# A change to a kernel

A Trainium2 kernel in raw Bass. Each change is traced through the code before it is run; then its result is given, and at the end why.

## The inputs

From the reference program:

~~~python
kernel_name = 'mk_xattn_ffn_d1_seqx_r8_4cdfe2'
~~~

The reference program's inputs, by name, type and shape:

~~~text
x: float32 [8, 128, 128]
ctx_1024: float32 [8, 128, 128]
L0_xattn_igate_w: float32 [8, 384]
L0_xattn_igate_b: float32 [8]
L0_xattn_fgate_w: float32 [8, 384]
L0_xattn_fgate_b: float32 [8]
L0_xattn_ln_scale: float32 [128]
L0_ffn_expert_tokens: float32 [8, 128]
L0_ffn_W1: float32 [8, 128, 512]
L0_ffn_b1: float32 [8, 512]
L0_ffn_W2: float32 [8, 512, 512]
L0_ffn_b2: float32 [8, 512]
L0_ffn_W3: float32 [8, 512, 128]
L0_ffn_b3: float32 [8, 128]
~~~

## The kernel

This version passes the check below. Parts that the changes do not touch are left out, as marked.

~~~python
from contextlib import ExitStack
import numpy as np
import concourse.bass as bass
from concourse import mybir
F32 = mybir.dt.float32
F32R = mybir.dt.float32r
BF16 = mybir.dt.bfloat16
F16 = mybir.dt.float16
I32 = mybir.dt.int32
U32 = mybir.dt.uint32
ALU = mybir.AluOpType
ACT = mybir.ActivationFunctionType
AX = mybir.AxisListType
B, S, D = 8, 128, 128
NH = 8
DH = D // NH
BH = B * NH
NE = 8
HID = 512
MC = HID // 128
T = B * S
EPS_NORMALIZER = 1e-6
EPS_LN = 1e-5
NEG = -1e38
MAIN = 320
CHUNKS = 9
GAP = 64
PLACES = CHUNKS * 128
REST = 256
PAD = 128
NC = NE * CHUNKS
WCOLS = HID + MC * HID + MC * D
def build(nc, x, ctx, igw, igb, fgw, fgb, lns, et, W1, b1, W2, b2, W3, b3, out, main=MAIN):
    es = ExitStack()
    with es:
        def sb(name, shape, dt=F32):
            return es.enter_context(nc.sbuf_tensor(name, shape, dt))
        def sem(name):
            return es.enter_context(nc.semaphore(name))
        xnd = nc.dram_tensor("xn_rows", (T + PAD, D), F32, kind="Internal").ap()
        wraw = sb("wraw", [128, NE, WCOLS])
        whi = [sb("whi0", [128, WCOLS], F32R)]
        wlo = [sb("wlo0", [128, WCOLS], F32R)]
        identf = sb("identf", [128, 128])
        identb = sb("identb", [128, 128], BF16)
        negb = sb("negb", [128, 128], BF16)
        trib = sb("trib", [128, 128], BF16)
        onesb = sb("onesb", [128, 128], BF16)
        iota = sb("iota", [128, 128])
        iotab = sb("iotab", [128, 128], F16)
        hmask = sb("hmask", [128, NH])
        minus_half = sb("minus_half", [128, NH])
        tokval = sb("tokval", [128, B])
        padval = sb("padval", [128, 1])
        ebase = sb("ebase", [128, NE])
        zrow = sb("zrow", [128, D])
        ones64 = sb("ones64", [BH, S])
        onecol = sb("onecol", [128, 1])
        sm = sb("sm", [128, 128])
        smt = sb("smt", [128, 128])
        gbias = sb("gbias", [128, 1])
        lnsb = sb("lnsb", [128, D])
        ohk = sb("ohk", [128, 2, B, NE])
        maskb = sb("maskb", [128, B, NE], BF16)
        prefb = sb("prefb", [128, B + 1, NE], BF16)
        top = sb("top", [128, 2, 8])
        topi = sb("topi", [128, 2, 8], U32)
        topf = sb("topf", [128, 2, 2])
        place = sb("place", [128, BH])
        placed = sb("placed", [128, 2, B, NE])
        sl = sb("sl", [128, 2 * B])
        sli = sb("sli", [128, 2 * B], I32)
        ci = sb("ci", [128, 2 * B], I32)
        ri = sb("ri", [128, 2 * B], I32)
        cf = sb("cf", [128, 2 * B])
        rf = sb("rf", [128, 2 * B])
        padterm = sb("padterm", [128, NC])
        ids = sb("ids", [128, NC], U32)
        cntf = sb("cntf", [128, 1])
        cnti = sb("cnti", [128, 1], I32)
        attn = ExitStack()
        def at(name, shape, dt=F32):
            return attn.enter_context(nc.sbuf_tensor(name, shape, dt))
        xs = at("xs", [128, B, D])
        cs_in = at("cs_in", [128, B, D])
        qn = at("qn", [128, B, D])
        qT = at("qT", [128, B, S])
        cT = at("cT", [128, B, S])
        v1 = at("v1", [128, B, NH, DH + 1])
        st1 = at("st1", [128, B, 6])
        mv1 = at("mv1", [128, B, 2])
        ve1 = at("ve1", [128, B])
        rs1 = at("rs1", [128, B])
# ... lines 94 to 105 left out
        LT = at("LT", [18, B, S], F32R)
        RH = at("RH", [18, 2, NH, S], F32R)
# ... lines 108 to 129 left out
        wq = mark.enter_context(nc.sbuf_tensor("wq", [128, B * (BH * 2 + NH)], F32))
        wc = mark.enter_context(nc.sbuf_tensor("wc", [128, B * (BH * 2 + NH)], F32))
# ... lines 132 to 137 left out
        xg = sb("xg", [128, 2, 3, D])
        xhi = sb("xhi", [128, MAIN], F32R)
        xlo = sb("xlo", [128, MAIN], F32R)
        g1 = sb("g1", [128, MC, MAIN])
        g1h = sb("g1h", [128, MC, MAIN], F32R)
        g1l = sb("g1l", [128, MC, MAIN], F32R)
        g2 = sb("g2", [128, MC, MAIN])
        g2h = sb("g2h", [128, MC, MAIN], F32R)
        g2l = sb("g2l", [128, MC, MAIN], F32R)
        yT = sb("yT", [128, MAIN])
        ys = sb("ys", [128, 2, 3, D])
        bank = [es.enter_context(nc.psum_tensor(f"bank{i}", [128, 512], F32)) for i in range(8)]
        names = """
        x_in0 x_in1 ctx_in0 ctx_in1 small_in ctx_small w_in0 w_in1 w_in2 w_in3 w_in4 w_in5 w_in6 w_in7
        const_zero const_done iota_done ve1_done rs1_done st1_done mv1_done qn_done sm_T smt_done
        qT_ps cT_ps qT_done cT_done wq_zero wpad_done v1_done gates_ps
        fgt_done nabs_done expn_done softplus_done logf_done lsum_done u_done cm_done mld_done nm_done em_done
        hi_done parts_done rows_in emT_ps max_in0 max_in1 emT_done delta_done rh_done lt_ones
        qbd_done qk_ps arg_ps dec_done cw_done pv_ps den1_done den_done den2_done rden_done hn_done st2_done mv2_done
        ve2_done rs2_done hl_done x2_done st3_done mv3_done ve3_done rs3_done xn_done xnT_ps xnT_done score_ps
        top_done topi_done topf_done oh_done mask_done pref_done rank_ps ge_done place_done base_done placed_done
        sl_done sli_done split_done splitf_done oha_done lists_ps padterm_done ids_done cnt_done cnti_done
        xn_out x2_out gathered0 gathered1 whi_done wlo_done xT_ps xhi_done xlo_done l1_ps gelu1_done g1h_done g1l_done
        l2_ps gelu2_done g2h_done g2l_done l3_ps yT_done y_ps ys_done added
        """.split()
        sm_ = {n: sem(n) for n in names}
        class Sems:
            pass
        s = Sems()
        s.__dict__.update(sm_)
        x_in = [s.x_in0, s.x_in1]
        ctx_in = [s.ctx_in0, s.ctx_in1]
        max_in = [s.max_in0, s.max_in1]
        gathered = [s.gathered0, s.gathered1]
        w_in = [sm_[f"w_in{e}"] for e in range(NE)]
        def wcol(w, p, layer, k, m):
            at_ = {1: 0, 2: HID, 3: HID + MC * HID}[layer]
            width = D if layer == 3 else HID
            c = at_ + k * width + m * 128
            return w[p][:, c:c + 128]
        def qk_bank(b, half):
            return bank[(2 * b + half) % 3]
        arg_bank = bank[3:5]
        pv_bank = bank[5:7]
        misc = bank[7]
        block = es.enter_context(nc.Block())
        @block.sync
        def _(sp):
            half = B // 2
            for i in range(2):
                sp.dma_start(xs[:, i * half:(i + 1) * half, :],
                             x[i * half:(i + 1) * half].rearrange("b s d -> s b d")).then_inc(x_in[i], 16)
                sp.dma_start(cs_in[:, i * half:(i + 1) * half, :],
                             ctx[i * half:(i + 1) * half].rearrange("b s d -> s b d")).then_inc(ctx_in[i], 16)
            for e in range(NE):
                sp.dma_start(wraw[:, e, 0:HID], W1[e]).then_inc(w_in[e], 16)
                sp.dma_start(wraw[:, e, HID:HID + MC * HID].rearrange("p (k n) -> p k n", k=MC),
                             W2[e].rearrange("(k p) n -> p k n", p=128)).then_inc(w_in[e], 16)
                sp.dma_start(wraw[:, e, HID + MC * HID:].rearrange("p (k n) -> p k n", k=MC),
                             W3[e].rearrange("(k p) n -> p k n", p=128)).then_inc(w_in[e], 16)
            sp.wait_ge(s.const_zero, 13)
            sp.dma_start(xnd[T:T + PAD, :], zrow[:]).then_inc(s.xn_out, 16)
            sp.dma_start(out[T:T + PAD, :], zrow[:]).then_inc(s.x2_out, 16)
            for b in range(B):
                sp.wait_ge(s.x2_done, b + 1)
                sp.dma_start(out[b * S:(b + 1) * S, :], x2[:, b, :]).then_inc(s.x2_out, 16)
                sp.wait_ge(s.xn_done, b + 1)
                sp.dma_start(xnd[b * S:(b + 1) * S, :], xn[:, b, :]).then_inc(s.xn_out, 16)
        @block.gpsimd
        def _(pool):
            g = nc.gpsimd
            g.memset(wq[:], 0.0).then_inc(s.wq_zero, 1)
            g.memset(wc[:], 0.0).then_inc(s.wq_zero, 1)
            g.memset(identf[:], 0.0).then_inc(s.const_zero, 1)
            g.memset(hmask[:], 0.25).then_inc(s.const_zero, 1)
            g.memset(minus_half[:], -0.5).then_inc(s.const_zero, 1)
# ... lines 214 to 217 left out
            g.memset(delta[:], 0.0).then_inc(s.const_zero, 1)
            g.memset(zrow[:], 0.0).then_inc(s.const_zero, 1)
            g.memset(ones64[:], 1.0).then_inc(s.const_zero, 1)
            g.memset(onecol[:], 1.0).then_inc(s.const_zero, 1)
            g.memset(prefb[:, 0, :], 0.0).then_inc(s.const_zero, 1)
            g.memset(v1[:, :, :, DH:DH + 1], 1.0).then_inc(s.const_zero, 1)
            g.memset(LT[:].bitcast(F32), 1.0).then_inc(s.lt_ones, 1)
            pool.wait_ge(s.const_zero, 13)
            g.affine_select(out=identf[:], in_=identf[:], compare_op=ALU.not_equal, fill=1.0, base=0,
                            pattern=[[-1, 128]], channel_multiplier=1).then_inc(s.const_done, 1)
            g.affine_select(out=identb[:], in_=identb[:], compare_op=ALU.not_equal, fill=1.0, base=0,
                            pattern=[[-1, 128]], channel_multiplier=1).then_inc(s.const_done, 1)
            g.affine_select(out=negb[:], in_=negb[:], compare_op=ALU.is_gt, fill=0.0, base=0,
                            pattern=[[-1, 128]], channel_multiplier=1).then_inc(s.const_done, 1)
            g.affine_select(out=trib[:], in_=trib[:], compare_op=ALU.is_gt, fill=0.0, base=0,
                            pattern=[[1, 128]], channel_multiplier=-1).then_inc(s.const_done, 1)
            g.affine_select(out=hmask[:], in_=hmask[:], compare_op=ALU.is_ge, fill=0.0, base=0,
                            pattern=[[-DH, NH]], channel_multiplier=1).then_inc(s.const_done, 1)
            pool.wait_ge(s.const_done, 5)
            g.affine_select(out=hmask[:], in_=hmask[:], compare_op=ALU.is_ge, fill=0.0, base=DH - 1,
                            pattern=[[DH, NH]], channel_multiplier=-1).then_inc(s.const_done, 1)
            g.affine_select(out=delta[:], in_=delta[:], compare_op=ALU.not_equal, fill=1.0, base=0,
                            pattern=[[-1, NH]], channel_multiplier=1).then_inc(s.const_done, 1)
            pool.wait_ge(s.const_done, 7)
            g.affine_select(out=delta[:], in_=delta[:], compare_op=ALU.not_equal, fill=1.0, base=-NH,
                            pattern=[[-1, NH]], channel_multiplier=1).then_inc(s.delta_done, 1)
            g.iota(iota[:], pattern=[[1, 128]], base=0, channel_multiplier=0,
                   allow_small_or_imprecise_dtypes=True).then_inc(s.iota_done, 1)
            g.iota(iotab[:], pattern=[[1, 128]], base=0, channel_multiplier=0,
                   allow_small_or_imprecise_dtypes=True).then_inc(s.iota_done, 1)
            g.iota(tokval[:], pattern=[[S, B]], base=-2 * T, channel_multiplier=1,
                   allow_small_or_imprecise_dtypes=True).then_inc(s.iota_done, 1)
            g.iota(padval[:], pattern=[[1, 1]], base=-T, channel_multiplier=1,
                   allow_small_or_imprecise_dtypes=True).then_inc(s.iota_done, 1)
            g.iota(ebase[:], pattern=[[PLACES, NE]], base=0, channel_multiplier=0,
                   allow_small_or_imprecise_dtypes=True).then_inc(s.iota_done, 1)
            pool.wait_ge(ctx_in[0], 16)
            pool.wait_ge(ctx_in[1], 16)
            g.tensor_copy(v1[:, :, :, 0:DH], cs_in[:].rearrange("p b (h c) -> p b h c", c=DH)).then_inc(s.v1_done, 1)
            pool.wait_ge(s.ve1_done, 1)
            g.tensor_tensor(rs1[:], ve1[:], minus_half[:], ALU.pow).then_inc(s.rs1_done, 1)
            def make_qbd(b):
                if b >= 2:
                    pool.wait_ge(s.qk_ps, b - 1)
                g.tensor_tensor(qbd[:, b % 2, :, :], qT[:, b:b + 1, :].to_broadcast([128, NH, S]),
                                hmask[:].unsqueeze(2).to_broadcast([128, NH, S]), ALU.mult).then_inc(s.qbd_done, 1)
            pool.wait_ge(s.qT_done, 2)
            make_qbd(0)
            make_qbd(1)
            for i in range(B + 3):
                if 2 <= i < B:
                    make_qbd(i)
                if 0 <= i - 1 < B:
                    b = i - 1
                    pool.wait_ge(s.ve2_done, b + 1)
                    g.tensor_tensor(rs2[:, b:b + 1], ve2[:, b:b + 1], minus_half[:, 0:1], ALU.pow)\
                        .then_inc(s.rs2_done, 1)
                if 0 <= i - 2 < B:
                    b = i - 2
                    pool.wait_ge(s.ve3_done, b + 1)
                    g.tensor_tensor(rs3[:, b:b + 1], ve3[:, b:b + 1], minus_half[:, 0:1], ALU.pow)\
                        .then_inc(s.rs3_done, 1)
            def gather(e):
                if e >= 2:
                    pool.wait_ge(s.xT_ps, e - 1)
                for c in range(3):
                    n = min(128, MAIN - 128 * c)
                    col = CHUNKS * e + c
                    g.indirect_dma_start(out=xg[0:n, e % 2, c, :], out_offset=None, in_=xnd,
                                         in_offset=bass.IndirectOffsetOnAxis(ap=ids[0:n, col:col + 1], axis=0))\
                        .then_inc(gathered[e % 2], 16)
            def weights_lo(e):
                pool.wait_ge(s.whi_done, e + 1)
                g.tensor_tensor(wlo[e % 2][:], wraw[:, e, :], whi[e % 2][:].bitcast(F32), ALU.subtract)\
                    .then_inc(s.wlo_done, 1)
            def scatter(e):
                pool.wait_ge(s.ys_done, e + 1)
                if e >= 1:
                    pool.wait_ge(s.added, 48 * e)
                for c in range(3):
                    n = min(128, MAIN - 128 * c)
                    col = CHUNKS * e + c
                    g.indirect_dma_start(out=out, out_offset=bass.IndirectOffsetOnAxis(ap=ids[0:n, col:col + 1], axis=0),
                                         in_=ys[0:n, e % 2, c, :], in_offset=None, compute_op=ALU.add)\
                        .then_inc(s.added, 16)
            weights_lo(0)
            pool.wait_ge(s.ids_done, 1)
            pool.wait_ge(s.xn_out, 16 * (B + 1))
            pool.wait_ge(s.x2_out, 16 * (B + 1))
            gather(0)
            gather(1)
            weights_lo(1)
            for e in range(NE):
                if e >= 1 and e + 1 < NE:
                    gather(e + 1)
                    weights_lo(e + 1)
                if e >= 1:
                    scatter(e - 1)
            scatter(NE - 1)
            pool.wait_ge(s.added, 48 * NE)
        @block.scalar
        def _(act):
            a = nc.scalar
            for i, (src, rows) in enumerate(((b1.rearrange("e (m p) -> (e m) p", p=128), NE * MC),
                                             (b2.rearrange("e (m p) -> (e m) p", p=128), NE * MC),
                                             (b3, NE), (et, NE))):
                lo = (0, 32, 64, 72)[i]
                act.dma_start(sm[lo:lo + rows, :], src).then_inc(s.small_in, 16)
            for c in range(3):
                act.dma_start(sm[80 + 8 * c:88 + 8 * c, :], igw[:, c * D:(c + 1) * D]).then_inc(s.small_in, 16)
                act.dma_start(sm[104 + 8 * c:112 + 8 * c, :], fgw[:, c * D:(c + 1) * D]).then_inc(s.small_in, 16)
            for b in range(B):
                act.dma_start(gbias[NH * b:NH * b + NH, :], igb.rearrange("(h o) -> h o", o=1)).then_inc(s.small_in, 16)
                act.dma_start(gbias[BH + NH * b:BH + NH * b + NH, :], fgb.rearrange("(h o) -> h o", o=1))\
                    .then_inc(s.small_in, 16)
            act.dma_start(lnsb[:], lns.partition_broadcast(128)).then_inc(s.small_in, 16)
            act.wait_ge(s.delta_done, 1)
            a.activation(RH[:], delta[:].unsqueeze(1).unsqueeze(3).to_broadcast([18, 2, NH, S]), ACT.Copy).then_inc(s.rh_done, 1)
            act.wait_ge(s.qT_ps, 4)
            a.activation(qT[:, 0:4, :], arg_bank[0][:].rearrange("p (b t) -> p b t", t=S), ACT.Copy).then_inc(s.qT_done, 1)
            act.wait_ge(s.qT_ps, 8)
            a.activation(qT[:, 4:8, :], arg_bank[1][:].rearrange("p (b t) -> p b t", t=S), ACT.Copy).then_inc(s.qT_done, 1)
            act.wait_ge(s.nabs_done, 1)
            a.activation(expn[:], nabs[:], ACT.Exp).then_inc(s.expn_done, 1)
            act.wait_ge(s.expn_done, 1)
            a.activation(nabs[:], expn[:], ACT.Ln, bias=onecol[0:BH, :]).then_inc(s.softplus_done, 1)
            act.wait_ge(s.mld_done, 1)
            a.activation(em[:], mld[:], ACT.Exp, scale=-1.0).then_inc(s.em_done, 1)
            act.wait_ge(s.parts_done, 2)
            act.wait_ge(s.lt_ones, 1)
            act.wait_ge(s.rh_done, 1)
            for b in range(B):
                for q in range(2):
                    act.dma_start(LT[NH * q:NH * q + NH, b, :].bitcast(F32), parts[NH * b:NH * b + NH, q, :].bitcast(F32)).then_inc(s.rows_in, 16)
            def max_rows(b):
                for q in range(2):
                    act.dma_start(RH[2 * NH + q:2 * NH + q + 1, b % 2, :, :].bitcast(F32), parts[NH * b:NH * b + NH, 2 + q, :].bitcast(F32))\
                        .then_inc(max_in[b % 2], 16)
            max_rows(0)
            max_rows(1)
            act.wait_ge(s.emT_ps, 1)
            a.activation(emT[:], misc[:, 0:BH], ACT.Copy).then_inc(s.emT_done, 1)
            for i in range(B + 3):
                if i < B:
                    b = i
                    if b >= 2:
                        act.wait_ge(s.pv_ps, b - 1)
                    for half in range(2):
                        act.wait_ge(s.arg_ps, 2 * b + half + 1)
                        a.activation(dec[:, b % 2, half * 4:half * 4 + 4, :],
                                     arg_bank[half][:].rearrange("p (h t) -> p h t", t=S), ACT.Exp).then_inc(s.dec_done, 1)
                    if b + 2 < B:
                        max_rows(b + 2)
                if 0 <= i - 3 < B:
                    b = i - 3
                    act.wait_ge(s.xnT_ps, b + 1)
                    a.activation(xnT[:, b % 2, :], misc[:, 0:S], ACT.Copy).then_inc(s.xnT_done, 1)
            def weights_hi(e):
                act.wait_ge(w_in[e], 48)
                if e >= 2:
                    act.wait_ge(s.l3_ps, e - 1)
                a.activation(whi[e % 2][:], wraw[:, e, :], ACT.Copy).then_inc(s.whi_done, 1)
            def gelu(e, layer):
                psd, done, split, dst, col = ((s.l1_ps, s.gelu1_done, s.g1l_done, g1, 0),
                                              (s.l2_ps, s.gelu2_done, s.g2l_done, g2, 32))[layer - 1]
                for m in range(MC):
                    act.wait_ge(psd, MC * e + m + 1)
                    if e >= 1:
                        act.wait_ge(split, MC * (e - 1) + m + 1)
                    a.activation(dst[:, m, :], bank[m][:, 0:MAIN], ACT.Gelu,
                                 bias=smt[:, col + MC * e + m:col + MC * e + m + 1]).then_inc(done, 1)
            weights_hi(0)
            act.wait_ge(s.ids_done, 1)
            act.wait_ge(s.xn_out, 16 * (B + 1))
            act.wait_ge(s.x2_out, 16 * (B + 1))
            weights_hi(1)
            gelu(0, 1)
            for e in range(NE):
                if 1 <= e and e + 1 < NE:
                    weights_hi(e + 1)
                gelu(e, 2)
                if e + 1 < NE:
                    gelu(e + 1, 1)
        @block.vector
        def _(dve):
            v = nc.vector
            for b in range(B):
                dve.wait_ge(x_in[b // 4], 16)
                v.bn_stats(st1[:, b, :], xs[:, b, :]).then_inc(s.st1_done, 1)
            for b in range(B):
                dve.wait_ge(s.st1_done, b + 1)
                v.bn_aggr(mv1[:, b, :], st1[:, b, :]).then_inc(s.mv1_done, 1)
            dve.wait_ge(s.mv1_done, B)
            v.tensor_scalar_add(ve1[:], mv1[:, :, 1], EPS_LN).then_inc(s.ve1_done, 1)
            dve.wait_ge(s.sm_T, 1)
            v.tensor_copy(smt[:], bank[0][:, 0:128]).then_inc(s.smt_done, 1)
            dve.wait_ge(s.smt_done, 1)
            dve.wait_ge(s.wq_zero, 2)
            pad = BH * 2 + NH
            def padded(w):
                return w[:].rearrange("p (b c) -> p b c", c=pad)[:, :, 0:2 * BH]\
                    .rearrange("p b (g c) -> p b g c", c=BH)[:, :, :, 0:NH]
            def gate_part(c):
                return smt[:, 80:128].rearrange("p (g c h) -> p g c h", g=2, c=3)[:, :, c, :]\
                    .unsqueeze(1).to_broadcast([128, B, 2, NH])
            for gg in range(2):
                v.tensor_copy(padded(wq)[:, :, gg, :], gate_part(0)[:, :, gg, :]).then_inc(s.wpad_done, 1)
                v.tensor_tensor(padded(wc)[:, :, gg, :], gate_part(1)[:, :, gg, :], gate_part(2)[:, :, gg, :],
                                ALU.add).then_inc(s.wpad_done, 1)
            dve.wait_ge(s.rs1_done, 1)
            for b in range(B):
# ... lines 429 to 435 left out
            dve.wait_ge(s.small_in, 16 * 27)
            v.tensor_scalar(fgt[:], pv_bank[0][BH:128, 0:S], gbias[BH:128, :], None, ALU.add).then_inc(s.fgt_done, 1)
            dve.wait_ge(s.fgt_done, 1)
            v.scalar_tensor_tensor(out=nabs[:], in0=fgt[:], scalar=-1.0, in1=fgt[:], op0=ALU.mult, op1=ALU.min)\
# ... lines 440 to 444 left out
            dve.wait_ge(s.const_zero, 13)
            v.tensor_tensor_scan(lsum[:], ones64[:], logf[:], 0.0, ALU.mult, ALU.add).then_inc(s.lsum_done, 1)
            dve.wait_ge(s.lsum_done, 1)
            v.scalar_tensor_tensor(out=u[:], in0=pv_bank[0][0:BH, 0:S], scalar=gbias[0:BH, :], in1=lsum[:],
# ... lines 449 to 462 left out
            def weigh(b):
                for half in range(2):
                    dve.wait_ge(s.dec_done, 2 * b + half + 1)
                    dve.wait_ge(s.qk_ps, b + 1)
                    if b >= 2:
                        dve.wait_ge(s.pv_ps, b - 1)
                    v.tensor_tensor(cw[:, b % 2, half * 4:half * 4 + 4, :],
                                    qk_bank(b, half)[:].rearrange("p (h t) -> p h t", t=S),
                                    dec[:, b % 2, half * 4:half * 4 + 4, :], ALU.mult).then_inc(s.cw_done, 1)
# ... lines 472 to 493 left out
            def residual(b):
# ... lines 495 to 499 left out
                v.scalar_tensor_tensor(out=x2[:, b, :], in0=hl[:, p, :], scalar=rs2[:, b:b + 1], in1=xs[:, b, :],
                                       op0=ALU.mult, op1=ALU.add).then_inc(s.x2_done, 1)
                dve.wait_ge(s.x2_done, b + 1)
                v.bn_stats(st3[:, p, :], x2[:, b, :]).then_inc(s.st3_done, 1)
# ... lines 504 to 507 left out
            def norm2(b):
                dve.wait_ge(s.rs3_done, b + 1)
                v.tensor_scalar(xn[:, b, :], x2[:, b, :], mv3[:, b, 0:1], rs3[:, b:b + 1], ALU.subtract, ALU.mult)\
                    .then_inc(s.xn_done, 1)
            def choose(b):
                p = b % 2
                sc = misc[:, 400:408]
                dve.wait_ge(s.score_ps, b + 1)
                v.max(top[:, p, :], sc).then_inc(s.top_done, 1)
                dve.wait_ge(s.top_done, b + 1)
                v.max_index(topi[:, p, :], top[:, p, :], sc).then_inc(s.topi_done, 1)
                dve.wait_ge(s.topi_done, b + 1)
                v.tensor_copy(topf[:, p, :], topi[:, p, 0:2]).then_inc(s.topf_done, 1)
                dve.wait_ge(s.topf_done, b + 1)
                for k in range(2):
                    v.tensor_scalar(ohk[:, k, b, :], iota[:, 0:NE], topf[:, p, k:k + 1], None, ALU.is_equal)\
                        .then_inc(s.oh_done, 1)
                dve.wait_ge(s.oh_done, 2 * b + 2)
                v.tensor_tensor(maskb[:, b, :], ohk[:, 0, b, :], ohk[:, 1, b, :], ALU.add).then_inc(s.mask_done, 1)
                dve.wait_ge(s.mask_done, b + 1)
                v.tensor_tensor(prefb[:, b + 1, :], prefb[:, b, :], maskb[:, b, :], ALU.add).then_inc(s.pref_done, 1)
                dve.wait_ge(s.pref_done, b + 1)
            for i in range(B + 4):
                if i < B:
                    weigh(i)
                if 0 <= i - 1 < B:
                    normalise(i - 1)
                if 0 <= i - 2 < B:
                    residual(i - 2)
                if 0 <= i - 3 < B:
                    norm2(i - 3)
                if 0 <= i - 4 < B:
                    choose(i - 4)
            rk = bank[0][:, 0:BH]
            dve.wait_ge(s.rank_ps, 1)
            v.tensor_scalar(place[:], rk, float(main), float(GAP), ALU.is_ge, ALU.mult).then_inc(s.ge_done, 1)
            dve.wait_ge(s.ge_done, 1)
            v.tensor_tensor(placed[:, 0, :, :], place[:].rearrange("p (b e) -> p b e", e=NE),
                            rk.rearrange("p (b e) -> p b e", e=NE), ALU.add).then_inc(s.place_done, 1)
            dve.wait_ge(s.place_done, 1)
            v.tensor_tensor(place[:].rearrange("p (b e) -> p b e", e=NE), placed[:, 0, :, :],
                            ebase[:].unsqueeze(1).to_broadcast([128, B, NE]), ALU.add).then_inc(s.base_done, 1)
            dve.wait_ge(s.base_done, 1)
            v.tensor_tensor(placed[:].rearrange("p k b e -> p k (b e)"), ohk[:].rearrange("p k b e -> p k (b e)"),
                            place[:].unsqueeze(1).to_broadcast([128, 2, BH]), ALU.mult).then_inc(s.placed_done, 1)
            dve.wait_ge(s.placed_done, 1)
            v.tensor_reduce(sl[:], placed[:].rearrange("p k b e -> p (k b) e"), axis=AX.X, op=ALU.add)\
                .then_inc(s.sl_done, 1)
            dve.wait_ge(s.sl_done, 1)
            v.tensor_copy(sli[:], sl[:]).then_inc(s.sli_done, 1)
            dve.wait_ge(s.sli_done, 1)
            v.tensor_scalar(ci[:], sli[:], 7, None, ALU.logical_shift_right).then_inc(s.split_done, 1)
            v.tensor_scalar(ri[:], sli[:], 127, None, ALU.bitwise_and).then_inc(s.split_done, 1)
            dve.wait_ge(s.split_done, 2)
            v.tensor_copy(cf[:], ci[:]).then_inc(s.splitf_done, 1)
            v.tensor_copy(rf[:], ri[:]).then_inc(s.splitf_done, 1)
            dve.wait_ge(s.splitf_done, 2)
            for b in range(B):
                for k in range(2):
                    j = k * B + b
                    v.tensor_scalar(ohb[:, j, :], iotab[:], rf[:, j:j + 1], None, ALU.is_equal).then_inc(s.oha_done, 1)
                    v.tensor_scalar(oha[:, j, :], iotab[:, 0:NC], cf[:, j:j + 1], tokval[:, b:b + 1],
                                    ALU.is_equal, ALU.mult).then_inc(s.oha_done, 1)
            v.tensor_reduce(cntf[:], bank[0][:, 128:128 + NE], axis=AX.X, op=ALU.max).then_inc(s.cnt_done, 1)
            dve.wait_ge(s.cnt_done, 1)
            v.tensor_copy(cnti[:], cntf[:]).then_inc(s.cnti_done, 1)
            lists = bank[1][:, 0:NC]
            dve.wait_ge(s.lists_ps, 1)
            v.tensor_scalar(padterm[:], lists, 0.0, padval[:, 0:1], ALU.is_equal, ALU.mult).then_inc(s.padterm_done, 1)
            dve.wait_ge(s.padterm_done, 1)
            v.scalar_tensor_tensor(out=ids[:], in0=lists, scalar=float(2 * T), in1=padterm[:], op0=ALU.add, op1=ALU.add)\
                .then_inc(s.ids_done, 1)
            def split_x(e):
                dve.wait_ge(s.xT_ps, e + 1)
                if e >= 1:
                    dve.wait_ge(s.l1_ps, MC * e)
                v.tensor_copy(xhi[:], bank[5][:, 0:MAIN]).then_inc(s.xhi_done, 1)
                dve.wait_ge(s.xhi_done, e + 1)
                v.tensor_tensor(xlo[:], bank[5][:, 0:MAIN], xhi[:].bitcast(F32), ALU.subtract).then_inc(s.xlo_done, 1)
            def split_g(e, layer):
                gd, hd, ld, g, gh, gl = ((s.gelu1_done, s.g1h_done, s.g1l_done, g1, g1h, g1l),
                                         (s.gelu2_done, s.g2h_done, s.g2l_done, g2, g2h, g2l))[layer - 1]
                for m in range(MC):
                    dve.wait_ge(gd, MC * e + m + 1)
                    v.tensor_copy(gh[:, m, :], g[:, m, :]).then_inc(hd, 1)
                    dve.wait_ge(hd, MC * e + m + 1)
                    v.tensor_tensor(gl[:, m, :], g[:, m, :], gh[:, m, :].bitcast(F32), ALU.subtract).then_inc(ld, 1)
            def finish_y(e):
                dve.wait_ge(s.l3_ps, e + 1)
                v.tensor_scalar(yT[:], bank[4][:, 0:MAIN], smt[:, 64 + e:65 + e], 0.5, ALU.add, ALU.mult)\
                    .then_inc(s.yT_done, 1)
            def rows_y(e):
                dve.wait_ge(s.y_ps, e + 1)
                if e >= 2:
                    dve.wait_ge(s.added, 48 * (e - 1))
                v.tensor_copy(ys[:, e % 2, 0:2, :], bank[6][:, 0:256].rearrange("p (c d) -> p c d", d=D))\
                    .then_inc(s.yT_done, 0) if False else None
                v.tensor_copy(ys[:, e % 2, :, :], bank[6][:, 0:384].rearrange("p (c d) -> p c d", d=D)).then_inc(s.ys_done, 1)
            split_x(0)
            split_g(0, 1)
            for e in range(NE):
                if e + 1 < NE:
                    split_x(e + 1)
                if e >= 1:
                    rows_y(e - 1)
                split_g(e, 2)
                if e + 1 < NE:
                    split_g(e + 1, 1)
                finish_y(e)
            rows_y(NE - 1)
        @block.tensor
        def _(pe):
            t = nc.tensor
            pe.wait_ge(s.const_done, 1)
            pe.wait_ge(s.small_in, 16 * 27)
            t.transpose(bank[0][:, 0:128], sm[:], identf[:]).then_inc(s.sm_T, 1)
            for b in range(B):
                pe.wait_ge(ctx_in[b // 4], 16)
                t.transpose(bank[6 + b // 4][:, (b % 4) * S:(b % 4 + 1) * S], cs_in[:, b, :], identf[:]).then_inc(s.cT_ps, 1)
            for b in range(B):
                pe.wait_ge(s.qn_done, b + 1)
                t.transpose(arg_bank[b // 4][:, (b % 4) * S:(b % 4 + 1) * S], qn[:, b, :], identf[:]).then_inc(s.qT_ps, 1)
            pe.wait_ge(s.wpad_done, 4)
            pe.wait_ge(s.qT_done, 2)
            pe.wait_ge(s.cT_done, 2)
            for b in range(B):
                t.matmul(pv_bank[0][:, 0:S], wc[:, 2 * BH * b:2 * BH * (b + 1)], cT[:, b, :], start=(b == 0), stop=False)
                last = t.matmul(pv_bank[0][:, 0:S], wq[:, 2 * BH * b:2 * BH * (b + 1)], qT[:, b, :],
                                start=False, stop=(b == B - 1))
            last.then_inc(s.gates_ps, 1)
            def attend(b):
                pe.wait_ge(s.qbd_done, b + 1)
                if b == 0:
                    pe.wait_ge(s.smt_done, 1)
                for half in range(2):
                    if 2 * b + half >= 3:
                        pe.wait_ge(s.cw_done, 2 * b + half - 2)
                    last = t.matmul(qk_bank(b, half)[:], cT[:, b, :],
                                    qbd[:, b % 2, half * 4:half * 4 + 4, :].rearrange("p h t -> p (h t)"),
                                    start=True, stop=True)
                last.then_inc(s.qk_ps, 1)
                if b == 0:
                    pe.wait_ge(s.rows_in, 16 * 16)
# ... lines 651 to 659 left out
            def values(b):
                if b >= 2:
                    pe.wait_ge(s.hn_done, b - 1)
                if b == 0:
                    pe.wait_ge(s.v1_done, 1)
                    pe.wait_ge(s.const_zero, 13)
                for h in range(NH):
                    pe.wait_ge(s.cw_done, 2 * b + h // 4 + 1)
                    last = t.matmul(pv_bank[b % 2][:, (DH + 1) * h:(DH + 1) * (h + 1)], cw[:, b % 2, h, :], v1[:, b, h, :],
                                    start=True, stop=True)
                last.then_inc(s.pv_ps, 1)
            def xn_transpose(b):
                pe.wait_ge(s.xn_done, b + 1)
                if b >= 1:
                    pe.wait_ge(s.topi_done, b)
                else:
                    pe.wait_ge(s.emT_done, 1)
                t.transpose(misc[:, 0:S], xn[:, b, :], identf[:]).then_inc(s.xnT_ps, 1)
            def scores(b):
                pe.wait_ge(s.xnT_done, b + 1)
                t.matmul(misc[:, 400:408], xnT[:, b % 2, :], smt[:, 72:80], start=True, stop=True)\
                    .then_inc(s.score_ps, 1)
# ... lines 682 to 702 left out
            def x_transpose(e):
                pe.wait_ge(gathered[e % 2], 48 * (e // 2 + 1))
                if e >= 1:
                    pe.wait_ge(s.xlo_done, e)
                for c in range(3):
                    n = min(128, MAIN - 128 * c)
                    last = t.transpose(bank[5][:, 128 * c:128 * c + n], xg[0:n, e % 2, c, :], identf[0:n, 0:n])
                last.then_inc(s.xT_ps, 1)
            def product(dst, e, layer, m, ks, ahi, alo):
                p = e % 2
                n = 0
                for k in range(ks):
                    for w, act_ in ((whi, ahi), (wlo, ahi), (whi, alo)):
                        last = t.matmul(dst, wcol(w, p, layer, k, m), act_(k), start=(n == 0), stop=(n == 3 * ks - 1))
                        n += 1
                return last
            def layer1(e):
                pe.wait_ge(s.xlo_done, e + 1)
                pe.wait_ge(s.wlo_done, e + 1)
                for m in range(MC):
                    if e >= 1:
                        pe.wait_ge(s.gelu2_done, MC * (e - 1) + m + 1)
                    product(bank[m][:, 0:MAIN], e, 1, m, 1, lambda k: xhi[:], lambda k: xlo[:]).then_inc(s.l1_ps, 1)
            def layer2(e):
                pe.wait_ge(s.g1l_done, MC * (e + 1))
                for m in range(MC):
                    product(bank[m][:, 0:MAIN], e, 2, m, MC, lambda k: g1h[:, k, :], lambda k: g1l[:, k, :])\
                        .then_inc(s.l2_ps, 1)
                    if m == 0 and e + 1 < NE:
                        x_transpose(e + 1)
                    if m == 1 and e >= 1:
                        y_transpose(e - 1)
            def layer3(e):
                pe.wait_ge(s.g2l_done, MC * (e + 1))
                if e >= 1:
                    pe.wait_ge(s.yT_done, e)
                product(bank[4][:, 0:MAIN], e, 3, 0, MC, lambda k: g2h[:, k, :], lambda k: g2l[:, k, :])\
                    .then_inc(s.l3_ps, 1)
            def y_transpose(e):
                pe.wait_ge(s.yT_done, e + 1)
                if e >= 1:
                    pe.wait_ge(s.ys_done, e)
                for c in range(3):
                    n = min(128, MAIN - 128 * c)
                    last = t.transpose(bank[6][0:n, 128 * c:128 * c + D], yT[:, 128 * c:128 * c + n], identf[:])
                last.then_inc(s.y_ps, 1)
            x_transpose(0)
            layer1(0)
            for e in range(NE):
                layer2(e)
                if e + 1 < NE:
                    layer1(e + 1)
                layer3(e)
            y_transpose(NE - 1)
NAMES = ["x", "ctx_1024", "L0_xattn_igate_w", "L0_xattn_igate_b", "L0_xattn_fgate_w", "L0_xattn_fgate_b",
         "L0_xattn_ln_scale", "L0_ffn_expert_tokens", "L0_ffn_W1", "L0_ffn_b1", "L0_ffn_W2", "L0_ffn_b2",
         "L0_ffn_W3", "L0_ffn_b3"]
def kernel(**inputs):
    import numpy as _np
    import concourse.bacc as _bacc
    from concourse import mybir as _mybir
    from concourse.bass_utils import run_bass_kernel_spmd as _run
    nc = _bacc.Bacc("TRN2", target_bir_lowering=False, num_devices=1)
    arrays, args = {}, []
    for name in NAMES:
        a = _np.ascontiguousarray(inputs[name])
        arrays[f"in_{name}"] = a
        args.append(nc.dram_tensor(f"in_{name}", a.shape, _mybir.dt.from_np(a.dtype), kind="ExternalInput").ap())
    out = nc.dram_tensor("out_rows", (T + PAD, D), F32, kind="ExternalOutput").ap()
# ... lines 772 to 775 left out
~~~

## The check

Each version is built for the chip and then run in the instruction-level simulator with its race detector on. The run must end, and the outputs must be finite and agree with the reference within bounds. A version can fail by a data race, a semaphore race, a deadlock, NaN or inf, wrong values, a read of memory that it has not written, or a refusal by the build. The simulator fills memory that was never written with NaN and refuses most reads of bytes that still belong to an earlier tile.

## Change 1, to the kernel above

~~~diff
--- before.py
+++ after.py
@@ -22,15 +22,17 @@
 EPS_NORMALIZER = 1e-6
 EPS_LN = 1e-5
 NEG = -1e38
-MAIN = 320
+MAIN = 272
 CHUNKS = 9
-GAP = 64
+GAP = 3 * 128 - MAIN
 PLACES = CHUNKS * 128
-REST = 256
+RC = 2
+REST = RC * 128
 PAD = 128
 NC = NE * CHUNKS
+STEPS = (CHUNKS - 3) // RC
 WCOLS = HID + MC * HID + MC * D
-def build(nc, x, ctx, igw, igb, fgw, fgb, lns, et, W1, b1, W2, b2, W3, b3, out, main=MAIN):
+def build(nc, x, ctx, igw, igb, fgw, fgb, lns, et, W1, b1, W2, b2, W3, b3, out):
     es = ExitStack()
     with es:
         def sb(name, shape, dt=F32):
@@ -78,6 +80,9 @@
         ids = sb("ids", [128, NC], U32)
         cntf = sb("cntf", [128, 1])
         cnti = sb("cnti", [128, 1], I32)
+        rids = sb("rids", [128, RC], U32)
+        rbias = sb("rbias", [128, 2 * MC + 1])
+        turn = sb("turn", [128, 1])
         attn = ExitStack()
         def at(name, shape, dt=F32):
             return attn.enter_context(nc.sbuf_tensor(name, shape, dt))
@@ -159,6 +164,8 @@
         sl_done sli_done split_done splitf_done oha_done lists_ps padterm_done ids_done cnt_done cnti_done
         xn_out x2_out gathered0 gathered1 whi_done wlo_done xT_ps xhi_done xlo_done l1_ps gelu1_done g1h_done g1l_done
         l2_ps gelu2_done g2h_done g2l_done l3_ps yT_done y_ps ys_done added
+        r_turn r_whi r_wlo r_ids r_bias r_gathered r_xT r_xhi r_xlo r_l1 r_gelu1 r_g1h r_g1l
+        r_l2 r_gelu2 r_g2h r_g2l r_l3 r_yT r_y r_ys r_added
         """.split()
         sm_ = {n: sem(n) for n in names}
         class Sems:
@@ -175,6 +182,9 @@
             width = D if layer == 3 else HID
             c = at_ + k * width + m * 128
             return w[p][:, c:c + 128]
+        def most_tokens(engine):
+            engine.wait_ge(s.cnti_done, 1)
+            return engine.value_load(cnti[0:1, 0:1], min_val=0, max_val=T)
         def qk_bank(b, half):
             return bank[(2 * b + half) % 3]
         arg_bank = bank[3:5]
@@ -313,8 +323,29 @@
                     weights_lo(e + 1)
                 if e >= 1:
                     scatter(e - 1)
+                if e == 2:
+                    most = most_tokens(pool)
             scatter(NE - 1)
             pool.wait_ge(s.added, 48 * NE)
+            with pool.If(most > MAIN):
+                g.memset(turn[:], 0.0).then_inc(s.r_turn, 1)
+                with pool.Fori(0, NE) as e:
+                    pool.wait_ge(s.r_whi, e + 1)
+                    g.tensor_tensor(wlo[0][:], wraw[:, bass.ds(e, 1), :].rearrange("p o w -> p (o w)"),
+                                    whi[0][:].bitcast(F32), ALU.subtract).then_inc(s.r_wlo, 1)
+                    for c in range(STEPS):
+                        pool.wait_ge(s.r_ids, STEPS * e + c + 1)
+                        for j in range(RC):
+                            g.indirect_dma_start(out=xg[:, 0, j, :], out_offset=None, in_=xnd,
+                                                 in_offset=bass.IndirectOffsetOnAxis(ap=rids[:, j:j + 1], axis=0))\
+                                .then_inc(s.r_gathered, 16)
+                        pool.wait_ge(s.r_ys, STEPS * e + c + 1)
+                        for j in range(RC):
+                            g.indirect_dma_start(out=out, out_offset=bass.IndirectOffsetOnAxis(ap=rids[:, j:j + 1], axis=0),
+                                                 in_=ys[:, 0, j, :], in_offset=None, compute_op=ALU.add)\
+                                .then_inc(s.r_added, 16)
+                        pool.wait_ge(s.r_added, 16 * RC * (STEPS * e + c + 1))
+                        g.memset(turn[:], 0.0).then_inc(s.r_turn, 1)
         @block.scalar
         def _(act):
             a = nc.scalar
@@ -398,6 +429,19 @@
                 gelu(e, 2)
                 if e + 1 < NE:
                     gelu(e + 1, 1)
+                if e == 2:
+                    most = most_tokens(act)
+            with act.If(most > MAIN):
+                with act.Fori(0, NE) as e:
+                    act.wait_ge(s.r_turn, STEPS * e + 1)
+                    a.activation(whi[0][:], wraw[:, bass.ds(e, 1), :].rearrange("p o w -> p (o w)"), ACT.Copy)\
+                        .then_inc(s.r_whi, 1)
+                    for c in range(STEPS):
+                        for psd, done, dst, col in ((s.r_l1, s.r_gelu1, g1, 0), (s.r_l2, s.r_gelu2, g2, MC)):
+                            act.wait_ge(psd, STEPS * e + c + 1)
+                            for m in range(MC):
+                                a.activation(dst[:, m, 0:REST], bank[m][:, 0:REST], ACT.Gelu,
+                                             bias=rbias[:, col + m:col + m + 1]).then_inc(done, 1)
         @block.vector
         def _(dve):
             v = nc.vector
@@ -540,7 +584,7 @@
                     choose(i - 4)
             rk = bank[0][:, 0:BH]
             dve.wait_ge(s.rank_ps, 1)
-            v.tensor_scalar(place[:], rk, float(main), float(GAP), ALU.is_ge, ALU.mult).then_inc(s.ge_done, 1)
+            v.tensor_scalar(place[:], rk, float(MAIN), float(GAP), ALU.is_ge, ALU.mult).then_inc(s.ge_done, 1)
             dve.wait_ge(s.ge_done, 1)
             v.tensor_tensor(placed[:, 0, :, :], place[:].rearrange("p (b e) -> p b e", e=NE),
                             rk.rearrange("p (b e) -> p b e", e=NE), ALU.add).then_inc(s.place_done, 1)
@@ -600,8 +644,6 @@
                 dve.wait_ge(s.y_ps, e + 1)
                 if e >= 2:
                     dve.wait_ge(s.added, 48 * (e - 1))
-                v.tensor_copy(ys[:, e % 2, 0:2, :], bank[6][:, 0:256].rearrange("p (c d) -> p c d", d=D))\
-                    .then_inc(s.yT_done, 0) if False else None
                 v.tensor_copy(ys[:, e % 2, :, :], bank[6][:, 0:384].rearrange("p (c d) -> p c d", d=D)).then_inc(s.ys_done, 1)
             split_x(0)
             split_g(0, 1)
@@ -614,7 +656,37 @@
                 if e + 1 < NE:
                     split_g(e + 1, 1)
                 finish_y(e)
+                if e == 2:
+                    most = most_tokens(dve)
             rows_y(NE - 1)
+            with dve.If(most > MAIN):
+                with dve.Fori(0, NE) as e:
+                    for c in range(STEPS):
+                        n = STEPS * e + c + 1
+                        dve.wait_ge(s.r_turn, n)
+                        v.tensor_copy(rbias[:, 0:MC], smt[:, bass.ds(MC * e, MC)])
+                        v.tensor_copy(rbias[:, MC:2 * MC], smt[:, bass.ds(NE * MC + MC * e, MC)])
+                        v.tensor_copy(rbias[:, 2 * MC:2 * MC + 1], smt[:, bass.ds(2 * NE * MC + e, 1)]).then_inc(s.r_bias, 1)
+                        v.tensor_copy(rids[:], ids[:, bass.ds(CHUNKS * e + 3 + RC * c, RC)]).then_inc(s.r_ids, 1)
+                        dve.wait_ge(s.r_xT, n)
+                        v.tensor_copy(xhi[:, 0:REST], bank[5][:, 0:REST]).then_inc(s.r_xhi, 1)
+                        dve.wait_ge(s.r_xhi, n)
+                        v.tensor_tensor(xlo[:, 0:REST], bank[5][:, 0:REST], xhi[:, 0:REST].bitcast(F32), ALU.subtract)\
+                            .then_inc(s.r_xlo, 1)
+                        for gd, hd, ld, gt, gh, gl in ((s.r_gelu1, s.r_g1h, s.r_g1l, g1, g1h, g1l),
+                                                       (s.r_gelu2, s.r_g2h, s.r_g2l, g2, g2h, g2l)):
+                            dve.wait_ge(gd, MC * n)
+                            v.tensor_copy(gh[:, :, 0:REST], gt[:, :, 0:REST]).then_inc(hd, 1)
+                            dve.wait_ge(hd, n)
+                            v.tensor_tensor(gl[:, :, 0:REST], gt[:, :, 0:REST], gh[:, :, 0:REST].bitcast(F32),
+                                            ALU.subtract).then_inc(ld, 1)
+                        dve.wait_ge(s.r_l3, n)
+                        dve.wait_ge(s.r_bias, n)
+                        v.tensor_scalar(yT[:, 0:REST], bank[4][:, 0:REST], rbias[:, 2 * MC:2 * MC + 1], 0.5,
+                                        ALU.add, ALU.mult).then_inc(s.r_yT, 1)
+                        dve.wait_ge(s.r_y, n)
+                        v.tensor_copy(ys[:, 0, 0:RC, :], bank[6][:, 0:REST].rearrange("p (c d) -> p c d", d=D))\
+                            .then_inc(s.r_ys, 1)
         @block.tensor
         def _(pe):
             t = nc.tensor
@@ -753,7 +825,35 @@
                 if e + 1 < NE:
                     layer1(e + 1)
                 layer3(e)
+                if e == 2:
+                    most = most_tokens(pe)
             y_transpose(NE - 1)
+            with pe.If(most > MAIN):
+                with pe.Fori(0, NE) as e:
+                    for c in range(STEPS):
+                        n = STEPS * e + c + 1
+                        pe.wait_ge(s.r_gathered, 16 * RC * n)
+                        for j in range(RC):
+                            last = t.transpose(bank[5][:, 128 * j:128 * j + 128], xg[:, 0, j, :], identf[:])
+                        last.then_inc(s.r_xT, 1)
+                        pe.wait_ge(s.r_xlo, n)
+                        if c == 0:
+                            pe.wait_ge(s.r_wlo, e + 1)
+                        for m in range(MC):
+                            last = product(bank[m][:, 0:REST], 0, 1, m, 1, lambda k: xhi[:, 0:REST], lambda k: xlo[:, 0:REST])
+                        last.then_inc(s.r_l1, 1)
+                        pe.wait_ge(s.r_g1l, n)
+                        for m in range(MC):
+                            last = product(bank[m][:, 0:REST], 0, 2, m, MC, lambda k: g1h[:, k, 0:REST],
+                                           lambda k: g1l[:, k, 0:REST])
+                        last.then_inc(s.r_l2, 1)
+                        pe.wait_ge(s.r_g2l, n)
+                        product(bank[4][:, 0:REST], 0, 3, 0, MC, lambda k: g2h[:, k, 0:REST],
+                                lambda k: g2l[:, k, 0:REST]).then_inc(s.r_l3, 1)
+                        pe.wait_ge(s.r_yT, n)
+                        for j in range(RC):
+                            last = t.transpose(bank[6][:, 128 * j:128 * j + D], yT[:, 128 * j:128 * j + 128], identf[:])
+                        last.then_inc(s.r_y, 1)
 NAMES = ["x", "ctx_1024", "L0_xattn_igate_w", "L0_xattn_igate_b", "L0_xattn_fgate_w", "L0_xattn_fgate_b",
          "L0_xattn_ln_scale", "L0_ffn_expert_tokens", "L0_ffn_W1", "L0_ffn_b1", "L0_ffn_W2", "L0_ffn_b2",
          "L0_ffn_W3", "L0_ffn_b3"]
~~~

### Trace

1. The diff in order.
 - Constants: `MAIN` 320 to 272, `GAP` 64 to 112, `RC` 2, `REST` still 256, `STEPS` = (9-3)//2 = 3. The `main` parameter is gone.
 - SBUF: `rids` [128,2] U32, `rbias` [128,9], `turn` [128,1].
 - 22 semaphores `r_*`, and the helper `most_tokens`.
 - Pool: `value_load` at e == 2, then an `If`/`Fori` with `wlo[0]`, gathers, scatters and `turn`.
 - ACT: the same load, then `whi[0]` and two rounds of Gelu on banks 0-3.
 - DVE: the threshold uses `MAIN`, a dead line leaves `rows_y`, and a remainder loop uses `rbias`, `rids`, `xhi`, `xlo`, `g*`, `yT`, `ys`.
 - PE: a remainder loop on banks 0-3, 4, 5 and 6.

2. Placement. `place` = rank + 112·(rank ≥ 272) + 1152·e. Rank 271 gives 271, rank 272 gives 384 (chunk 3, row 0), and rank 1023 gives 1135, below 1152. The main path covers places 0..271. The remainder covers chunks 3..8 as `CHUNKS * e + 3 + RC * c`: columns 3,4 for e=0,c=0, columns 43,44 for e=4,c=2, and columns 70,71 for e=7,c=2, out of 72. No token falls between, and no index leaves `ids`.

3. Main path at 272. Chunk widths are 128, 128, 16. The last transpose reads `xg[0:16]` with `identf[0:16, 0:16]` into bank 5 columns 256:272. `y_transpose` writes `bank[6][0:16, 256:384]`, while `rows_y` still reads all 128 partitions of columns 0:384. Are partitions 16..127 unwritten? The context transposes for b=0..3 filled `bank[6][:, 0:512]` on all partitions, so stale finite data is read. The scatter takes only `ys[0:16, ...]` for c=2, so it never leaves.

4. The removed line in `rows_y`. `A if False else None` evaluated to None and emitted nothing. No wait went with it.

5. Space and semaphores. The 27 vectors of width MAIN (`xhi`, `xlo`, six of 4, `yT`) shrink by 48·4·27 = 5184 bytes per partition; the three new tiles add 48 bytes. The attention-side peak cannot be formed, because lines 94-137 are partly left out; growth there is only those few bytes. Counting the names gives 121 + 22 = 143 semaphores, under the 256 on the core, of which some are reserved. How `whi`/`wlo` get a second entry is also in left-out lines.

6. `most_tokens`. Each of four engines waits `cnti_done` ≥ 1 and reads `cnti[0:1, 0:1]`. DVE raises it before `ids_done`, well before any e == 2 trip, so no cycle arises. The count comes from bank 0 columns 128:136, whose matmul is left out. The branch may well be taken, since 2048 assignments over 8 experts average 256.

7. Entry into the branch. Could ACT overwrite `whi[0]` while main matmuls read it? ACT waits `r_turn` ≥ 1, and Pool raises that only after `added` ≥ 384. Scatter 7 waited `ys_done` ≥ 8, which needs `y_transpose(7)`, issued by PE after `layer3(7)`. The Trainium skill states matmuls complete in program order, so all main reads are over. DVE's writes to `rbias` and `rids` wait for the same count. PE starts with `r_gathered` ≥ 32, further down this chain.

8. Counting trips. Pool raises `r_turn` to 1, then once per step. DVE at n = 3e+c+1 waits `r_turn` ≥ n: n=1 is met initially, n=2 after step 1, and n=24 after step 23. ACT waits 3e+1, meaning all steps of earlier experts are finished: 1, 13 at e=4, 22 at e=7. `r_whi` and `r_wlo` reach e+1. `r_ids`, `r_l1`, `r_l2`, `r_l3`, `r_yT`, `r_y`, `r_ys` rise once per step. `r_gelu1/2` rise by 4, matching `MC * n`. `r_gathered` and `r_added` rise by 32, matching `16 * RC * n`. Each following DMA pair is issued only after the previous pair landed, so no partial increments from a later pair fill a count.

9. Cycle search for step 1. DVE `r_ids` leads to the Pool gathers (after `r_whi` and `wlo`), then PE transposes, DVE `xhi`/`xlo`, PE layer 1, ACT Gelu, DVE split, PE layer 2, ACT, DVE, PE layer 3, DVE `yT`, PE transpose, DVE `ys`, Pool scatter and `r_turn`. No engine waits for something it would itself issue later.

10. `rbias`. The first two copies carry no increment, and ACT never waits on `r_bias`. Can Gelu read unfinished biases? The third copy and `rids` follow on the strictly FIFO vector queue. The skill says the following op starts only after the pipe drains, but also warns that this does not protect an immediately following same-engine read. Here the reader is ACT, behind `r_ids`, a gather, DVE's wait on `r_xT`, `xhi`, `xlo` and `r_l1`. DVE's own read of column 8 has `r_bias` ≥ n. Overwriting at n+1 follows `r_gelu2` ≥ 4n and `r_y` ≥ n. The remaining doubt is only whether a checker lets a later vector increment cover earlier copies.

11. PSUM reuse. Layer 2 rewrites banks 0-3 after `r_g1l` n, which follows all four Gelu reads. Layer 1 of n+1 follows the second Gelu through `r_g2l` n. Bank 5 is rewritten after `r_xlo` n, bank 4 after `r_yT` n, and bank 6 after DVE's `r_ys` n by way of Pool's turn and the next gather. No two engines meet in a bank.

12. SBUF reuse. `wlo[0]` for e+1 follows `r_whi` e+2, which needs `r_turn` 3e+4, hence the last layer 3 of e. `xg[:, 0]` is rewritten after its transpose, `ys` after `r_added`, and `g1h`/`g2h` after the next `r_gelu`, itself behind PE's earlier products. Consecutive writes of `turn` are separated by a DVE wait on `r_turn` and Pool's wait on the resulting `r_ids`.

13. Values. Bias columns 4e, 32+4e and 64+e match the `sm` rows 0, 32 and 64. `rids` copies integers up to 1151, exact in fp32. Empty places give T + p, a zeroed row of `xnd` and a spare row of `out`. The two scatters of a step may both add into spare rows; real tokens are distinct within an expert, and experts are separated by `r_added`. The main scatters overlap the same way in spare rows whenever an expert has fewer than 256 tokens. `product(..., 0, ...)` selects `whi[0]`, `wlo[0]`.

14. Operand legality. Pool touches only SBUF and DRAM. PSUM is read by ACT and DVE, one PSUM input each. Matmuls are 256 or 272 columns within one bank. The dynamic slices are along the free dimension. The call to `build` is left out, so whether it passed `main` is not visible.

15. Weighing. No ordering gap or count mismatch appears on the printed lines. The riskiest new access is ACT's read of `rbias`, closed by the `r_ids`-to-`r_l1` chain and `act.wait_ge(psd, STEPS * e + c + 1)`. Residual risk lies in the builder's handling of register-valued waits and the unseen count matmul. The forecast is a pass.

Verdict before the run: it passes the check (chance of passing: 77 in 100).

### Result

The version failed with a data race.

~~~text
RaceCondition: Single-core race (core 0)
READ(out_rows) without proper synchronization with prior op WRITE(out_rows) that updates r_added to 16, but this READ only waited on r_added >= 0. Both are SDMA packets (numbered per (queue, engine) ring, over the whole run, in the order their producers registered them): prior is packet #50 on SWDGE queue 0 (qPoolDynamic) engine 0; current is packet #51 on SWDGE queue 0 (qPoolDynamic) engine 0: same ring (engine 0), but no packet from #50 up to (not including) #51 carries DMB, and a bit on the later packet itself orders nothing before it. Remedy: DMB on the earlier packet (or one between them) [cut]
Prior Instruction I-436 :  PL DMACopy out=[dt.float32@out_rows_set:[[128, 1152], [1, 128]]] in=[dt.float32@ys_set:[[768, 128], [1, 128]], dt.uint32@rids_set:[[2, 128], [1, 1]], R[Pool_last_index_434]] queue=qPoolDynamic mode=Copy oob_is_err=True cce_op=AluOpType.add single_packet=False ant_dge_precooked=False  update:S[r_added]+=16
Current Instruction I-439 :  PL DMACopy out=[dt.float32@out_rows_set:[[128, 1152], [1, 128]]] in=[dt.float32@ys_set+128:[[768, 128], [1, 128]], dt.uint32@rids_set+1:[[2, 128], [1, 1]], R[Pool_last_index_437]] queue=qPoolDynamic mode=Copy oob_is_err=True cce_op=AluOpType.add single_packet=False ant_dge_precooked=False  update:S[r_added]+=16
~~~

## Trying a fix

Step 13 saw that two scatters of a step may meet in spare rows, but excused it. The message, cut after its remedy, names them: I-436 adds by `rids` column 0 and takes `r_added` to 16; I-439 adds by column 1, its read of `out_rows` having waited only for 0. An empty place of row p holds T + p in either column, so whenever both have one at p, both read and write row T + p. Packet #51 follows #50 on one ring, which does not order its read after #50's write. The new `for j in range(RC)` scatter loop waits only after the pair; each add needs the previous one's full count. The main `scatter` has the same slip: chunks 1 and 2 share spare rows below 144 tokens. Both are mended on Pool, the issuer.

~~~diff
--- before.py
+++ after.py
@@ -303,7 +303,7 @@
             def scatter(e):
                 pool.wait_ge(s.ys_done, e + 1)
-                if e >= 1:
-                    pool.wait_ge(s.added, 48 * e)
                 for c in range(3):
+                    if e >= 1 or c >= 1:
+                        pool.wait_ge(s.added, 48 * e + 16 * c)
                     n = min(128, MAIN - 128 * c)
                     col = CHUNKS * e + c
@@ -345,5 +345,5 @@
                                                  in_=ys[:, 0, j, :], in_offset=None, compute_op=ALU.add)\
                                 .then_inc(s.r_added, 16)
-                        pool.wait_ge(s.r_added, 16 * RC * (STEPS * e + c + 1))
+                            pool.wait_ge(s.r_added, 16 * (RC * (STEPS * e + c) + j + 1))
                         g.memset(turn[:], 0.0).then_inc(s.r_turn, 1)
         @block.scalar
~~~

Each accumulate now lands before Pool issues the next. In the remainder the counts are 16 and 32 in step one and end at 768, the last wait of a step equalling the old one; in the main path they are 48e + 16c. Pool waits only for DMAs already issued, so no cycle arises, and no space is added. The remaining risk is a fault later in the loop, such as `rbias` ordering, which the first step's race hid. Chance of passing: 82 in 100.

The patched version passed the check.

The run confirms that waiting for each scatter's full count in the remainder loop closes the race; the patched version was not run on a chip. The patch cures the fault and gives up the overlap between scatters of one step and, in the main path, of one expert. The hunk in `scatter` was not tested alone, so it is not proven. The feared `rbias` fault did not show.

## Why change 1 failed

The deciding rule is in the message and in the Trainium skill's DMA page: being on one ring does not order a later packet's read after an earlier packet's write, and an accumulate overlapping another on the same bytes can lose an addition. At `MAIN = 320` the main scatters shared spare rows only below 192 tokens, so the drawn inputs likely protected them. A chip can lose additions in spare rows; whether anyone reads them is decided in left-out lines. If nothing reads them, the lost additions do not reach the result.

The trace in hindsight. Step 13 went wrong. It wrote "The two scatters of a step may both add into spare rows", then set this aside because "real tokens are distinct within an expert". It assumed that a race counts only when the bytes matter, although the check fails a version for any data race, whatever the bytes are used for. With 2048 assignments over 8 experts, some expert has at most 256 tokens, so its columns 3 and 4 are entirely empty: once the branch is taken, an overlap is certain.

The same step's threshold for the main path is also false. At `MAIN = 272`, chunks 1 and 2 share a spare row only when an expert has fewer than 144 tokens, not 256; at 320 the figure is 192. That error made the passing kernel look more exposed than it was.

Step 8 checked that one pair of DMAs does not overlap the next pair, but never checked the two scatters inside a pair, between which the patched version now waits. Step 15's "No ordering gap" was false for that reason: the gap is in the printed scatter loop.

To carry over. When a change issues DMAs on one tensor with no wait between them, compute the rows that each may touch, those of padding indices included. A row that one DMA writes and a later one reads or writes is a race even when its values are never used; an accumulate does both.
